# A change to a kernel

A Trainium2 kernel in raw Bass. Each change is traced through the code before it is run; then its result is given, and at the end why.

## The inputs

From the reference program:

~~~python
kernel_name = 'mk_macaron_d1_jaxref_r8_24dc01'
~~~

The reference program's inputs, by name, type and shape:

~~~text
L0_attn_x: float32 [4, 512, 128]
L0_attn_Wk: float32 [128, 128]
L0_attn_Wq: float32 [128, 128]
L0_attn_Wv: float32 [128, 128]
L0_attn_Wa: float32 [128, 128]
L0_attn_Wb: float32 [128, 128]
L0_ffn_Wqkv: float32 [6, 128, 3072]
L0_ffn_q_scale: float32 [6, 64]
L0_ffn_k_scale: float32 [6, 64]
L0_ffn_Wo: float32 [6, 1024, 128]
L0_ffn_ln_g: float32 [6, 128]
L0_ffn_ln_b: float32 [6, 128]
L0_ffn_W1: float32 [6, 128, 682]
L0_ffn_b1: float32 [6, 682]
L0_ffn_W2: float32 [6, 341, 128]
L0_ffn_b2: float32 [6, 128]
~~~

## The kernel

This version passes the check below.

~~~python
from contextlib import ExitStack
import concourse.bass as bass
from concourse import mybir
F32 = mybir.dt.float32
F32R = mybir.dt.float32r
BF16 = mybir.dt.bfloat16
ALU = mybir.AluOpType
ACT = mybir.ActivationFunctionType
AX_X = mybir.AxisListType.X
P = 128
B, S, D = 4, 512, 128
LAYERS, HEADS, DH, WIN = 6, 16, 64, 32
HALF = DH // 2
GH = P // HALF
GROUPS = HEADS // GH
TILES = S // P
WPT = P // WIN
PAIRS = HEADS // 2
FF = D * 4 * 2 // 3
CHUNKS = [(c, min(P, FF - c)) for c in range(0, FF, P)]
NC = len(CHUNKS)
ITERS = LAYERS * B
SPAN = P + WIN
QK_SCALE = 8.0
LN_EPS = 1e-5
NORM_EPS = 1e-12
MASKED = -1e30
VEC = 6 + 2 * NC + 1
def need(eng, sem, count):
    if not isinstance(count, int) or count > 0:
        eng.wait_ge(sem, count)
def macaron(nc, x_t, w_qk, w_v, w_o, w_1, w_2, vec, rot, mask, ident, a_w, sel, spread_sel, out):
    with ExitStack() as ctx:
        def sb(name, shape, dt=F32):
            return ctx.enter_context(nc.sbuf_tensor(name, shape, dt))
        def ps(name, shape):
            return ctx.enter_context(nc.psum_tensor(name, shape, F32))
        def sem(name):
            return ctx.enter_context(nc.semaphore(name))
        X = sb("X", [P, B, S])
        Z = sb("Z", [P, B, S])
        wqk = sb("wqk", [P, GROUPS, 4, P])
        wv = sb("wv", [P, HEADS * DH])
        wo = sb("wo", [P, PAIRS, D])
        w1 = sb("w1", [P, 2 * FF])
        w2 = sb("w2", [P, NC, D])
        attn_w = sb("attn_w", [P, 5, D])
        vecs = sb("vecs", [P, LAYERS, VEC])
        vqk = sb("vqk", [P, 4])
        vff = sb("vff", [P, VEC - 4])
        rotary = sb("rotary", [P, 4, S])
        cq, sq_, ck, sk = (rotary[:, i, :] for i in range(4))
        identity = sb("identity", [P, P])
        identity16 = sb("identity16", [P, P], BF16)
        mask16 = sb("mask16", [P, 2, 2 * GH * 2 * WIN], BF16)
        head_sel = sb("head_sel", [P, WIN])
        mean_w = sb("mean_w", [P, P])
        xs = sb("xs", [P, S])
        squares = sb("squares", [P, 4, S])
        sumsq = sb("sumsq", [P, 2, S])
        q_terms = sb("q_terms", [P, 4, S])
        k_terms = sb("k_terms", [P, 4, S])
        q_rotated = sb("q_rotated", [P, 2, 2, S])
        k_rotated = sb("k_rotated", [P, 2, S])
        k_normed = sb("k_normed", [P, 2, S])
        khat = sb("khat", [P, 2, GH, WIN + S])
        tok_sums = sb("tok_sums", [P, 2 * TILES, WIN])
        norm2 = sb("norm2", [P, 2 * TILES * GH])
        inv2 = sb("inv2", [P, 2 * TILES * GH])
        inv_q = sb("inv_q", [P, 2, TILES * GH])
        inv_k = sb("inv_k", [P, TILES, GH])
        k_split = sb("k_split", [P, TILES, WIN], F32R)
        turned = sb("turned", [P, TILES * WIN])
        k_rows = sb("k_rows", [P, TILES * WIN], F32R)
        ln_split = sb("ln_split", [P, TILES, WIN], F32R)
        ln_rows = sb("ln_rows", [P, TILES * WIN], F32R)
        row_sel = sb("row_sel", [P, WPT, P], F32R)
        row_max = sb("row_max", [P, TILES * GH])
        row_sum = sb("row_sum", [P, TILES * GH])
        inv_sum = sb("inv_sum", [P, TILES * GH])
        probs = sb("probs", [P, TILES * GH, 2 * WIN])
        probs_t = sb("probs_t", [P, TILES, GH, 2, WIN])
        band = sb("band", [P, TILES, GH, SPAN])
        V = sb("V", [P, TILES, HEADS * DH])
        heads_out = sb("heads_out", [P, PAIRS, S])
        z_mid = sb("z_mid", [P, S])
        z_shift = sb("z_shift", [P, S])
        centred = sb("centred", [P, S])
        ln_sq = sb("ln_sq", [P, S])
        ln_var = sb("ln_var", [P, TILES])
        ln_inv = sb("ln_inv", [P, TILES])
        ln_rstd = sb("ln_rstd", [P, TILES])
        ln_out = sb("ln_out", [P, S])
        ln_aff = sb("ln_aff", [P, S])
        gate = sb("gate", [P, NC, S])
        hidden = sb("hidden", [P, NC, S])
        primer = sb("primer", [P, 3])
        p4 = ps("p4", [P, 4, S])
        pq, pk = p4[:, 0:2, :], p4[:, 2:4, :]
        pS = ps("pS", [P, 2, S])
        pO = ps("pO", [P, S])
        pM = ps("pM", [P, S])
        consts_in, consts_cast, cleared = sem("consts_in"), sem("consts_cast"), sem("cleared")
        wqk_in = [sem(f"wqk_in{g}") for g in range(GROUPS)]
        wv_in, wo_in, wff_in = sem("wv_in"), sem("wo_in"), sem("wff_in")
        xs_ready = sem("xs_ready")
        q_proj, k_proj, squared, paired = sem("q_proj"), sem("k_proj"), sem("squared"), sem("paired")
        q_prod, k_prod, q_rot, k_rot = sem("q_prod"), sem("k_prod"), sem("q_rot"), sem("k_rot")
        summed, by_token, clamped, inverted, rooted = (
            sem("summed"), sem("by_token"), sem("clamped"), sem("inverted"), sem("rooted"))
        k_low, k_rowed, rstd_low, rstd_rowed = sem("k_low"), sem("k_rowed"), sem("rstd_low"), sem("rstd_rowed")
        k_turned, rstd_turned, n_turned = sem("k_turned"), sem("rstd_turned"), sem("n_turned")
        spread_k, k_norm, khat_in = sem("spread_k"), sem("k_norm"), sem("khat_in")
        scored, maxed, shifted, scaled, expd = (sem("scored"), sem("maxed"), sem("shifted"), sem("scaled"), sem("expd"))
        rows_summed, sums_inverted, normed = sem("rows_summed"), sem("sums_inverted"), sem("normed")
        transposed, placed, valued, o_saved = sem("transposed"), sem("placed"), sem("valued"), sem("o_saved")
        v_proj, v_saved = sem("v_proj"), sem("v_saved")
        vqk_set, vff_set = sem("vqk_set"), sem("vff_set")
        o_proj, z_mid_set, z_shifted = sem("o_proj"), sem("z_mid_set"), sem("z_shifted")
        mean_done, centred_set, ln_squared, var_done = (sem("mean_done"), sem("centred_set"), sem("ln_squared"), sem("var_done"))
        var_eps, var_inverted, rstd_set, rstd_spread = (sem("var_eps"), sem("var_inverted"), sem("rstd_set"), sem("rstd_spread"))
        ln_scaled, ln_done = sem("ln_scaled"), sem("ln_done")
        gates_up, values_up, gelu_done, hidden_set = (sem("gates_up"), sem("values_up"), sem("gelu_done"), sem("hidden_set"))
        ff_down, z_done = sem("ff_down"), sem("z_done")
        n_mean, n_centred, n_squared, n_var, n_eps, n_inv, n_rstd, n_low, n_rowed, n_spread, n_done = (
            sem("n_" + s) for s in ("mean", "centred", "squared", "var", "eps", "inv", "rstd", "low", "rowed", "spread", "done"))
        x_updated = sem("x_updated")
        a_kqv, a_k, a_v, a_q, a_ak, a_u, a_aks, a_us, a_scores, a_max, a_exp = (
            sem("a_" + s) for s in ("kqv", "k", "v", "q", "ak", "u", "aks", "us", "scores", "max", "exp"))
        a_sum, a_isum, a_norm, a_tr, a_trs, a_trd, a_out, a_done = (
            sem("a_" + s) for s in ("sum", "isum", "norm", "tr", "trs", "trd", "out", "done"))
        out_stored = sem("out_stored")
        block = ctx.enter_context(nc.Block())
        CONSTS = 8 * 16
        def has(g, back, prev, cur):
            return cur if g >= back else prev
        def batch(t, n):
            return t[:, bass.ds(n % B, 1), :].rearrange("p a s -> p (a s)")
        def emit(body, eng, n0):
            body(n0, prev=False, cur=True)
            with eng.Fori(n0 + 1, n0 + ITERS) as n:
                body(n, prev=True, cur=True)
            body(n0 + ITERS, prev=True, cur=False)
        @block.sync
        def _(sp):
            for dst, src in ((X[:], x_t), (vecs[:], vec), (rotary[:], rot), (identity[:], ident),
                             (squares[:, 0:2, :], mask), (head_sel[:], sel), (squares[:, 2, :], spread_sel),
                             (attn_w[:].rearrange("p a m -> p (a m)"), a_w)):
                sp.dma_start(dst, src).then_inc(consts_in, 16)
            def load_qk(layer, g):
                sp.dma_start(wqk[:, g, :, :].rearrange("p a m -> p (a m)"),
                             w_qk[bass.ds(layer, 1), g, :, :].rearrange("a p m -> p (a m)")).then_inc(wqk_in[g], 16)
            def load_v(layer):
                sp.dma_start(wv[:], w_v[bass.ds(layer, 1), :, :].rearrange("a p m -> p (a m)")).then_inc(wv_in, 16)
            def load_o(layer):
                sp.dma_start(wo[:].rearrange("p a m -> p (a m)"),
                             w_o[bass.ds(layer, 1), :, :].rearrange("a p m -> p (a m)")).then_inc(wo_in, 16)
            def load_ff(layer):
                sp.dma_start(w1[:], w_1[bass.ds(layer, 1), :, :].rearrange("a p m -> p (a m)")).then_inc(wff_in, 16)
                sp.dma_start(w2[:].rearrange("p a m -> p (a m)"),
                             w_2[bass.ds(layer, 1), :, :].rearrange("a p m -> p (a m)")).then_inc(wff_in, 16)
            for g in range(GROUPS):
                load_qk(0, g)
            load_v(0)
            load_o(0)
            load_ff(0)
            sp.wait_ge(cleared, 7)
            def spread(u):
                need(sp, k_norm, u + 1)
                for h in range(GH):
                    sp.dma_start(khat[HALF * h:HALF * (h + 1), :, h, WIN:],
                                 k_normed[HALF * h:HALF * (h + 1), :, :]).then_inc(khat_in, 16)
            def layer_loads(lay, first, last):
                for row in range(B):
                    for g in range(GROUPS):
                        spread(4 * (B * lay + row) + g)
                        if row == 0 and g == 3 and not first:
                            load_o(lay % LAYERS)
                        if row == 1 and g == 0 and not first:
                            load_ff(lay % LAYERS)
                        if row == B - 1 and not last:
                            load_qk((lay + 1) % LAYERS, g)
                            if g == 3:
                                load_v((lay + 1) % LAYERS)
            layer_loads(0, True, False)
            with sp.Fori(1, 2 * LAYERS - 1) as lay:
                layer_loads(lay, False, False)
            layer_loads(2 * LAYERS - 1, False, True)
            sp.wait_ge(x_updated, 2)
            sp.dma_start(out, X[:]).then_inc(out_stored, 16)
            sp.wait_ge(out_stored, 16)
        @block.tensor
        def _(pe):
            mm = nc.tensor.matmul
            pe.wait_ge(consts_in, CONSTS)
            pe.wait_ge(consts_cast, 3)
            pe.wait_ge(cleared, 7)
            def spread(rows):
                by_window = pM[:].rearrange("p (j q t) -> p j q t", j=TILES, q=WPT)
                for q in range(WPT):
                    last = mm(by_window[:, :, q, :], row_sel[:, q, :], rows[:], start=True, stop=True)
                return last
            def layer_norm(k, src):
                need(pe, n_done, k + 1)
                mm(pM[:], mean_w[:], src, start=True, stop=True).then_inc(n_mean, 1)
                need(pe, n_squared, k + 1)
                for j in range(TILES):
                    last = mm(pM[:, j:j + 1], ln_sq[:, P * j:P * (j + 1)], mean_w[:, 0:1], start=True, stop=True)
                last.then_inc(n_var, 1)
                need(pe, n_rowed, k + 1)
                spread(ln_rows).then_inc(n_spread, 1)
            def attention(b):
                wk_, wq_, wv_, wa_, wb_ = (attn_w[:, i, :] for i in range(5))
                need(pe, a_done, b + 1)
                mm(p4[:, 0, :], wk_, batch(Z, b), start=True, stop=True)
                mm(p4[:, 1, :], wq_, batch(Z, b), start=True, stop=True)
                mm(p4[:, 2, :], wv_, batch(Z, b), start=True, stop=True).then_inc(a_kqv, 1)
                need(pe, a_k, b + 1)
                mm(p4[:, 3, :], wa_, squares[:, 0, :], start=True, stop=True).then_inc(a_ak, 1)
                need(pe, a_v, b + 1)
                for j in range(TILES):
                    last = mm(pO[:, P * j:P * (j + 1)], squares[:, 2, P * j:P * (j + 1)], wb_, start=True, stop=True)
                last.then_inc(a_u, 1)
                need(pe, a_aks, b + 1)
                need(pe, a_q, b + 1)
                for i in range(TILES):
                    last = mm(p4[:, i, :], squares[:, 1, P * i:P * (i + 1)], squares[:, 3, :], start=True, stop=True)
                last.then_inc(a_scores, 1)
                need(pe, a_norm, b + 1)
                for j in range(TILES):
                    for i in range(TILES):
                        last = mm(p4[:, j, P * i:P * (i + 1)], q_terms[:, i, P * j:P * (j + 1)], identity[:],
                                  start=True, stop=True)
                last.then_inc(a_tr, 1)
                need(pe, a_trs, b + 1)
                need(pe, a_trd, b + 1)
                need(pe, a_us, b + 1)
                for j in range(TILES):
                    last = mm(pS[:, 0, :], sumsq[:, 0, P * j:P * (j + 1)], k_terms[:, j, :],
                              start=(j == 0), stop=(j == TILES - 1))
                last.then_inc(a_out, 1)
            def spread_keys(u):
                need(pe, k_rowed, u + 1)
                spread(k_rows).then_inc(spread_k, 1)
            def body(n, prev, cur, st):
                for g in range(GROUPS):
                    u = 4 * n + g
                    if cur:
                        need(pe, xs_ready, n + 1 + st)
                        need(pe, wqk_in[g], 16 * (n // B + 1))
                        need(pe, k_prod, u)
                        mm(pk[:, 0, :], wqk[:, g, 2, :], xs[:], start=True, stop=True)
                        mm(pk[:, 1, :], wqk[:, g, 3, :], xs[:], start=True, stop=True).then_inc(k_proj, 1)
                        if g in (1, 2):
                            spread_keys(u - 1)
                        need(pe, q_prod, u)
                        mm(pq[:, 0, :], wqk[:, g, 0, :], xs[:], start=True, stop=True)
                        mm(pq[:, 1, :], wqk[:, g, 1, :], xs[:], start=True, stop=True).then_inc(q_proj, 1)
                    def values(pair):
                        need(pe, o_saved, 2 * (u - 3) + pair)
                        if pair == 0:
                            need(pe, placed, u - 2)
                            need(pe, v_saved, 2 * TILES * (n + 1 if g == 3 else n))
                        for hh in range(2):
                            h = 2 * pair + hh
                            feat = (GH * ((g - 3) % GROUPS) + h) * DH
                            for j in range(TILES):
                                wide = min(SPAN, S - P * j)
                                last = mm(pO[DH * hh:DH * (hh + 1), P * j:P * j + wide],
                                          V[:, j, feat:feat + DH], band[:, j, h, 0:wide],
                                          start=(j == 0), stop=(j == TILES - 1), skip_group_check=True)
                        last.then_inc(valued, 1)
                    def scores(half):
                        qr = q_rotated[:, (g - 1) % 2, :, :]
                        mm(pS[:, half, :], identity16[:], mask16[:, half, :], start=True, stop=False,
                           skip_group_check=True)
                        for j in range(2):
                            cols = j * GH * 2 * WIN
                            for ab in range(2):
                                for q in range(WPT):
                                    w = WPT * (2 * half + j) + q
                                    last = mm(pS[WIN * q:WIN * (q + 1), half, cols:cols + GH * 2 * WIN],
                                              qr[:, ab, WIN * w:WIN * (w + 1)],
                                              khat[:, ab, :, WIN * w:WIN * (w + 2)],
                                              start=False, stop=(ab == 1), skip_group_check=True)
                        return last
                    if has(g, 3, prev, cur):
                        values(0)
                    if g == 3 and prev:
                        need(pe, ln_squared, n)
                        need(pe, centred_set, n)
                        for j in range(TILES):
                            last = mm(pM[:, j:j + 1], ln_sq[:, P * j:P * (j + 1)], mean_w[:, 0:1], start=True, stop=True)
                        last.then_inc(var_done, 1)
                    if has(g, 3, prev, cur):
                        values(1)
                    if cur:
                        need(pe, paired, 2 * u + 2)
                        need(pe, k_norm, u)
                        if g == 0:
                            need(pe, z_done, n)
                        if g == 3 and prev:
                            need(pe, var_eps, n)
                        if g == 3 and not prev:
                            need(pe, v_saved, 2 * TILES * (n + 1))
                        for qk in range(2):
                            by_window = sumsq[:, qk, :].rearrange("p (j q t) -> p j q t", j=TILES, q=WPT)
                            for q in range(WPT):
                                last = mm(pM[WIN * q:WIN * (q + 1), P * qk:P * (qk + 1)], head_sel[:],
                                          by_window[:, :, q, :], start=True, stop=True, skip_group_check=True)
                        last.then_inc(summed, 1)
                    if has(g, 1, prev, cur):
                        need(pe, shifted, u - 1)
                        need(pe, q_rot, u)
                        need(pe, khat_in, 16 * GH * u)
                        scores(0)
                    if g == 3 and prev:
                        need(pe, rstd_rowed, n)
                        if cur:
                            need(pe, by_token, u + 1)
                        spread(ln_rows).then_inc(rstd_spread, 1)
                    if has(g, 1, prev, cur):
                        scores(1).then_inc(scored, 1)
                    if cur:
                        if g == 3 and prev:
                            need(pe, ln_scaled, n)
                        if g >= 2:
                            spread_keys(u)
                    if g == 2 and prev:
                        need(pe, wo_in, 16 * ((n - 1) // B + 1))
                        need(pe, o_saved, 8 * n)
                        for i in range(PAIRS):
                            last = mm(pO[:], wo[:, i, :], heads_out[:, i, :], start=(i == 0), stop=(i == PAIRS - 1))
                        last.then_inc(o_proj, 1)
                    if g == 2 and cur:
                        need(pe, wv_in, 16 * (n // B + 1))
                        need(pe, k_norm, u + 1)
                        for c in range(2 * TILES):
                            j, half = divmod(c, 2)
                            if c == 1 and prev:
                                need(pe, z_mid_set, n)
                            if c >= 2:
                                need(pe, v_saved, 2 * TILES * n + c - 1)
                            mm((pM if c % 2 == 0 else pO)[:], xs[:, P * j:P * (j + 1)], wv[:, S * half:S * (half + 1)],
                               start=True, stop=True).then_inc(v_proj, 1)
                    if g == 2 and prev:
                        need(pe, z_shifted, n)
                        if cur:
                            need(pe, v_saved, 2 * TILES * (n + 1))
                        mm(pM[:], mean_w[:], z_shift[:], start=True, stop=True).then_inc(mean_done, 1)
                    if g == 3 and prev:
                        need(pe, ln_done, n)
                        need(pe, wff_in, 32 * ((n - 1) // B + 1))
                        for c, bank in enumerate((pq[:, 0, :], pq[:, 1, :], pk[:, 0, :])):
                            if cur:
                                need(pe, q_prod if c < 2 else k_prod, u + 1)
                            f, m = CHUNKS[c]
                            mm(bank[0:m, :], w1[:, FF + f:FF + f + m], ln_aff[:], start=True, stop=True)\
                                .then_inc(gates_up, 1)
                        need(pe, o_saved, 2 * (u - 3) + 2 if cur else 8 * n)
                        if cur:
                            need(pe, k_norm, u + 1)
                        for c, bank in enumerate((pk[:, 1, :], pM[:], pO[:])):
                            f, m = CHUNKS[c]
                            mm(bank[0:m, :], w1[:, f:f + m], ln_aff[:], start=True, stop=True).then_inc(values_up, 1)
                        need(pe, hidden_set, NC * n)
                        for c in range(NC):
                            m = CHUNKS[c][1]
                            last = mm(pM[:], w2[0:m, c, :], hidden[0:m, c, :], start=(c == 0), stop=(c == NC - 1))
                        last.then_inc(ff_down, 1)
            with pe.Fori(0, B) as b:
                layer_norm(b, batch(X, b))
            emit(lambda n, prev, cur: body(n, prev, cur, 0), pe, 0)
            pe.wait_ge(x_updated, 1)
            with pe.Fori(0, B) as b:
                layer_norm(B + b, batch(X, b))
            pe.wait_ge(n_done, 2 * B + 1)
            with pe.Fori(0, B) as b:
                attention(b)
            pe.wait_ge(a_done, B + 1)
            with pe.Fori(0, B) as b:
                layer_norm(2 * B + b, batch(X, b))
            emit(lambda n, prev, cur: body(n, prev, cur, 1), pe, ITERS)
        @block.scalar
        def _(act):
            run = nc.scalar.activation
            act.wait_ge(cleared, 7)
            def root_rstd():
                run(ln_split[:, :, 0:GH], ln_inv[:].unsqueeze(2).to_broadcast([P, TILES, GH]), ACT.Sqrt)
                return run(ln_rstd[:], ln_inv[:], ACT.Sqrt)
            def layer_norm(k):
                need(act, n_centred, k + 1)
                run(ln_sq[:], centred[:], ACT.Square).then_inc(n_squared, 1)
                need(act, n_inv, k + 1)
                root_rstd().then_inc(n_rstd, 1)
            def attention(b):
                need(act, a_kqv, b + 1)
                run(squares[:, 0, :], p4[:, 0, :], ACT.Copy).then_inc(a_k, 1)
                run(squares[:, 2, :], p4[:, 2, :], ACT.Copy).then_inc(a_v, 1)
                need(act, a_ak, b + 1)
                run(squares[:, 3, :], p4[:, 3, :], ACT.Copy).then_inc(a_aks, 1)
                need(act, a_max, b + 1)
                for i in range(TILES):
                    last = run(q_terms[:, i, :], p4[:, i, :], ACT.Exp, bias=row_max[:, i:i + 1])
                last.then_inc(a_exp, 1)
                need(act, a_tr, b + 1)
                run(k_terms[:, 0:2, :], p4[:, 0:2, :], ACT.Copy).then_inc(a_trs, 1)
            def shift_in(n, n_ready):
                need(act, z_done, n_ready + 1)
                run(xs[0:D // 2, :], batch(Z, n)[0:D // 2, :], ACT.Copy)
                run(xs[D // 2:D, 1:S], batch(Z, n)[D // 2:D, 0:S - 1], ACT.Copy).then_inc(xs_ready, 1)
            def body(n, prev, cur):
                for g in range(GROUPS):
                    u = 4 * n + g
                    g3 = (g - 3) % GROUPS
                    def save_values(pair):
                        need(act, valued, 2 * (u - 3) + pair + 1)
                        run(heads_out[:, 2 * g3 + pair, :], pO[:], ACT.Copy).then_inc(o_saved, 1)
                    def place():
                        need(act, transposed, u - 1)
                        need(act, valued, 2 * (u - 2))
                        for q in range(WPT):
                            rows = slice(WIN * q, WIN * (q + 1))
                            run(band[rows, :, :, WIN * q:WIN * (q + 1)], probs_t[rows, :, :, 1, :], ACT.Copy)
                        for q in range(1, WPT):
                            rows = slice(WIN * q, WIN * (q + 1))
                            run(band[WIN * (q - 1):WIN * q, :, :, WIN * q:WIN * (q + 1)],
                                probs_t[rows, :, :, 0, :], ACT.Copy)
                        run(band[P - WIN:P, 0:TILES - 1, :, P:SPAN], probs_t[0:WIN, 1:TILES, :, 0, :], ACT.Copy)\
                            .then_inc(placed, 1)
                    if cur:
                        need(act, k_proj, u + 1)
                        need(act, paired, 2 * u - 1)
                        run(squares[:, 0:2, :], pk, ACT.Square).then_inc(squared, 1)
                        need(act, q_proj, u + 1)
                        need(act, paired, 2 * u)
                        run(squares[:, 2:4, :], pq, ACT.Square).then_inc(squared, 1)
                    if g == 3 and cur:
                        need(act, v_proj, 2 * TILES * (n + 1))
                        shift_in(n + 1, n - 1)
                    if has(g, 3, prev, cur):
                        if g == 3:
                            need(act, o_proj, n)
                        save_values(0)
                    if has(g, 2, prev, cur):
                        need(act, scaled, u - 1)
                        run(probs[:], probs[:], ACT.Exp, scale=QK_SCALE).then_inc(expd, 1)
                    if has(g, 3, prev, cur):
                        save_values(1)
                    if g == 3 and prev:
                        need(act, var_inverted, n)
                        root_rstd().then_inc(rstd_set, 1)
                    if cur:
                        need(act, inverted, u + 1)
                        need(act, scaled, u - 1)
                        need(act, k_rowed, u)
                        keys = inv2[:, TILES * GH:].rearrange("p (j h) -> p j h", h=GH)
                        run(k_split[:, :, 0:GH], keys, ACT.Sqrt)
                        run(inv_k[:], keys, ACT.Sqrt)
                        run(inv_q[:, g % 2, :], inv2[:, 0:TILES * GH], ACT.Sqrt).then_inc(rooted, 1)
                    if has(g, 2, prev, cur) and g < 3:
                        place()
                    if g == 2 and cur:
                        need(act, valued, 8 * n)
                        for c in range(2 * TILES):
                            j, half = divmod(c, 2)
                            need(act, v_proj, 2 * TILES * n + c + 1)
                            run(V[:, j, S * half:S * (half + 1)], (pM if c % 2 == 0 else pO)[:], ACT.Copy)\
                                .then_inc(v_saved, 1)
                    if g == 2 and prev:
                        need(act, centred_set, n)
                        run(ln_sq[:], centred[:], ACT.Square).then_inc(ln_squared, 1)
                    if g == 3 and prev:
                        need(act, ln_scaled, n)
                        need(act, z_done, n)
                        run(ln_aff[:], ln_out[:], ACT.Identity, bias=vff[:, 1:2]).then_inc(ln_done, 1)
                        for c, bank in enumerate((pq[:, 0, :], pq[:, 1, :], pk[:, 0, :])):
                            m = CHUNKS[c][1]
                            need(act, gates_up, NC * (n - 1) + c + 1)
                            run(gate[0:m, c, :], bank[0:m, :], ACT.Gelu, bias=vff[0:m, 3 + NC + c:4 + NC + c])\
                                .then_inc(gelu_done, 1)
                    if has(g, 2, prev, cur) and g == 3:
                        place()
            with act.Fori(0, B) as b:
                layer_norm(b)
            act.wait_ge(n_done, B + 1)
            shift_in(0, 0)
            emit(body, act, 0)
            with act.Fori(0, B) as b:
                layer_norm(B + b)
            with act.Fori(0, B) as b:
                attention(b)
            with act.Fori(0, B) as b:
                layer_norm(2 * B + b)
            act.wait_ge(n_done, 3 * B + 1)
            shift_in(ITERS, ITERS)
            emit(body, act, ITERS)
        @block.vector
        def _(dve):
            v = nc.vector
            v.memset(khat[:], 0.0).then_inc(cleared, 1)
            v.memset(band[:], 0.0).then_inc(cleared, 1)
            v.memset(xs[:], 0.0).then_inc(cleared, 1)
            v.memset(z_shift[:], 0.0).then_inc(cleared, 1)
            v.memset(mean_w[:], 1.0 / D).then_inc(cleared, 1)
            v.memset(k_split[:].bitcast(F32), 0.0).then_inc(cleared, 1)
            v.memset(ln_split[:].bitcast(F32), 0.0).then_inc(cleared, 1)
            for i, primed in enumerate((z_done, n_done, a_done)):
                v.memset(primer[:, i:i + 1], 0.0).then_inc(primed, 1)
            dve.wait_ge(consts_in, CONSTS)
            v.tensor_copy(identity16[:], identity[:]).then_inc(consts_cast, 1)
            v.tensor_copy(mask16[:], squares[:, 0:2, :]).then_inc(consts_cast, 1)
            v.tensor_copy(row_sel[:].rearrange("p q m -> p (q m)"), squares[:, 2, :]).then_inc(consts_cast, 1)
            dve.wait_ge(cleared, 7)
            def rows_of(split, value, rows, low, turned_, count):
                v.tensor_tensor(split[:, :, GH:2 * GH], value, split[:, :, 0:GH].bitcast(F32), ALU.subtract)\
                    .then_inc(low, 1)
                need(dve, low, count)
                v.transpose(turned[:], split[:].bitcast(F32).rearrange("p j r -> p (j r)")).then_inc(turned_, 1)
                need(dve, turned_, count)
                return v.tensor_copy(rows[:], turned[:])
            def layer_norm(k, src, dst):
                need(dve, n_mean, k + 1)
                need(dve, n_done, k + 1)
                v.tensor_tensor(centred[:], src, pM[:], ALU.subtract).then_inc(n_centred, 1)
                need(dve, n_var, k + 1)
                v.tensor_scalar(ln_var[:], pM[:, 0:TILES], LN_EPS, None, ALU.add).then_inc(n_eps, 1)
                need(dve, n_eps, k + 1)
                v.reciprocal(ln_inv[:], ln_var[:]).then_inc(n_inv, 1)
                need(dve, n_rstd, k + 1)
                rows_of(ln_split, ln_rstd[:].unsqueeze(2).to_broadcast([P, TILES, GH]), ln_rows, n_low, n_turned, k + 1)\
                    .then_inc(n_rowed, 1)
                need(dve, n_spread, k + 1)
                v.tensor_tensor(dst, centred[:], pM[:], ALU.mult).then_inc(n_done, 1)
            def attention(b):
                need(dve, a_kqv, b + 1)
                v.tensor_copy(squares[:, 1, :], p4[:, 1, :]).then_inc(a_q, 1)
                need(dve, a_u, b + 1)
                v.tensor_copy(sumsq[:, 0, :], pO[:]).then_inc(a_us, 1)
                need(dve, a_scores, b + 1)
                v.tensor_reduce(row_max[:, 0:TILES], p4[:], AX_X, ALU.max, negate=True).then_inc(a_max, 1)
                need(dve, a_exp, b + 1)
                v.reduce_sum(row_sum[:, 0:TILES], q_terms[:], AX_X).then_inc(a_sum, 1)
                need(dve, a_sum, b + 1)
                v.reciprocal(inv_sum[:, 0:TILES], row_sum[:, 0:TILES]).then_inc(a_isum, 1)
                need(dve, a_isum, b + 1)
                v.tensor_tensor(q_terms[:], q_terms[:], inv_sum[:, 0:TILES].unsqueeze(2).to_broadcast([P, TILES, S]),
                                ALU.mult).then_inc(a_norm, 1)
                need(dve, a_tr, b + 1)
                v.tensor_copy(k_terms[:, 2:4, :], p4[:, 2:4, :]).then_inc(a_trd, 1)
                need(dve, a_out, b + 1)
                v.tensor_tensor(batch(X, b), batch(X, b), pS[:, 0, :], ALU.add).then_inc(a_done, 1)
            def body(n, prev, cur, st):
                if cur:
                    need(dve, k_prod, 4 * n)
                    layer = n // B - LAYERS * st
                    v.tensor_copy(vqk[:], vecs[:, bass.ds(layer, 1), 0:4].rearrange("p a c -> p (a c)"))\
                        .then_inc(vqk_set, 1)
                    need(dve, vqk_set, n + 1)
                for g in range(GROUPS):
                    u = 4 * n + g
                    def terms(dst, src, vcol, cos, sin, which=(0, 1, 2, 3)):
                        for i in which:
                            half, table = ((0, cos), (1, sin), (1, cos), (0, sin))[i]
                            last = v.scalar_tensor_tensor(out=dst[:, i, :], in0=src[:, half, :],
                                                          scalar=vqk[:, vcol + half:vcol + half + 1], in1=table,
                                                          op0=ALU.mult, op1=ALU.mult)
                        return last
                    if cur:
                        need(dve, squared, 2 * u + 1)
                        need(dve, k_rot, u)
                        terms(k_terms, pk, 2, ck, sk).then_inc(k_prod, 1)
                    if has(g, 2, prev, cur):
                        need(dve, expd, u - 1)
                        v.reduce_sum(row_sum[:], probs[:], AX_X).then_inc(rows_summed, 1)
                        need(dve, rows_summed, u - 1)
                        v.reciprocal(inv_sum[:], row_sum[:]).then_inc(sums_inverted, 1)
                    if g == 3 and prev:
                        need(dve, var_done, n)
                        v.tensor_scalar(ln_var[:], pM[:, 0:TILES], LN_EPS, None, ALU.add).then_inc(var_eps, 1)
                        need(dve, var_eps, n)
                        v.reciprocal(ln_inv[:], ln_var[:]).then_inc(var_inverted, 1)
                    if cur:
                        need(dve, summed, u + 1)
                        need(dve, clamped, u)
                        v.transpose(tok_sums[:].rearrange("p a b -> p (a b)"), pM[:, 0:2 * P]).then_inc(by_token, 1)
                        need(dve, by_token, u + 1)
                        need(dve, inverted, u)
                        v.tensor_scalar(norm2[:].rearrange("p (a h) -> p a h", h=GH), tok_sums[:, :, 0:GH],
                                        NORM_EPS ** 2, None, ALU.max).then_inc(clamped, 1)
                        need(dve, clamped, u + 1)
                        need(dve, rooted, u)
                        v.reciprocal(inv2[:], norm2[:]).then_inc(inverted, 1)
                        need(dve, squared, 2 * u + 2)
                        need(dve, q_rot, u)
                        terms(q_terms, pq, 0, cq, sq_, (0, 1))
                        need(dve, rooted, u + 1)
                        need(dve, spread_k, u)
                        rows_of(k_split, inv_k[:], k_rows, k_low, k_turned, u + 1).then_inc(k_rowed, 1)
                        terms(q_terms, pq, 0, cq, sq_, (2, 3)).then_inc(q_prod, 1)
                    if g == 3 and prev:
                        need(dve, rstd_set, n)
                        rows_of(ln_split, ln_rstd[:].unsqueeze(2).to_broadcast([P, TILES, GH]), ln_rows, rstd_low, rstd_turned, n)\
                            .then_inc(rstd_rowed, 1)
                    if has(g, 2, prev, cur):
                        need(dve, normed, u - 1)
                        need(dve, placed, u - 2)
                        v.transpose(probs_t[:].rearrange("p j h b t -> p (j h b t)"),
                                    probs[:].rearrange("p r s -> p (r s)")).then_inc(transposed, 1)
                    if g == 3 and prev:
                        need(dve, rstd_spread, n)
                        v.scalar_tensor_tensor(out=ln_out[:], in0=centred[:], scalar=vff[:, 0:1], in1=pM[:],
                                               op0=ALU.mult, op1=ALU.mult).then_inc(ln_scaled, 1)
                    if has(g, 1, prev, cur):
                        need(dve, scored, u)
                        scores = pS[:].rearrange("p b (r s) -> p (b r) s", s=2 * WIN)
                        v.reduce_max(row_max[:], scores, AX_X).then_inc(maxed, 1)
                        need(dve, maxed, u)
                        need(dve, transposed, u - 1)
                        v.tensor_tensor(probs[:], scores, row_max[:].unsqueeze(2).to_broadcast([P, TILES * GH, 2 * WIN]),
                                        ALU.subtract).then_inc(shifted, 1)
                    if cur:
                        need(dve, spread_k, u + 1)
                        need(dve, k_rot, u + 1)
                        need(dve, khat_in, 16 * GH * u)
                        v.tensor_tensor(k_normed[:], k_rotated[:], pM[:].unsqueeze(1).to_broadcast([P, 2, S]),
                                        ALU.mult).then_inc(k_norm, 1)
                    if g == 2 and prev:
                        need(dve, z_done, n)
                        layer = (n - 1) // B - LAYERS * st
                        v.tensor_copy(vff[:], vecs[:, bass.ds(layer, 1), 4:].rearrange("p a c -> p (a c)"))\
                            .then_inc(vff_set, 1)
                        need(dve, o_proj, n)
                        v.tensor_tensor(z_mid[:], batch(Z, n - 1), pO[:], ALU.add).then_inc(z_mid_set, 1)
                        need(dve, z_mid_set, n)
                        v.tensor_copy(z_shift[0:D // 2, :], z_mid[0:D // 2, :])
                        v.tensor_copy(z_shift[D // 2:D, 1:S], z_mid[D // 2:D, 0:S - 1]).then_inc(z_shifted, 1)
                        need(dve, z_shifted, n)
                        need(dve, mean_done, n)
                        v.tensor_tensor(centred[:], z_shift[:], pM[:], ALU.subtract).then_inc(centred_set, 1)
                    if g == 3 and prev:
                        need(dve, vff_set, n)
                        for c, bank in enumerate((pk[:, 1, :], pM[:], pO[:])):
                            m = CHUNKS[c][1]
                            need(dve, gelu_done, NC * (n - 1) + c + 1)
                            need(dve, values_up, NC * (n - 1) + c + 1)
                            v.scalar_tensor_tensor(out=hidden[0:m, c, :], in0=bank[0:m, :], scalar=vff[0:m, 3 + c:4 + c],
                                                   in1=gate[0:m, c, :], op0=ALU.add, op1=ALU.mult)\
                                .then_inc(hidden_set, 1)
                        need(dve, ff_down, n)
                        v.scalar_tensor_tensor(out=batch(Z, n - 1), in0=pM[:], scalar=vff[:, 2:3], in1=z_mid[:],
                                               op0=ALU.add, op1=ALU.add).then_inc(z_done, 1)
            with dve.Fori(0, B) as b:
                layer_norm(b, batch(X, b), batch(Z, b))
            dve.wait_ge(n_done, B + 1)
            emit(lambda n, prev, cur: body(n, prev, cur, 0), dve, 0)
            dve.wait_ge(z_done, ITERS + 1)
            v.scalar_tensor_tensor(out=X[:], in0=Z[:], scalar=0.5, in1=X[:], op0=ALU.mult, op1=ALU.add)\
                .then_inc(x_updated, 1)
            dve.wait_ge(x_updated, 1)
            with dve.Fori(0, B) as b:
                layer_norm(B + b, batch(X, b), batch(Z, b))
            with dve.Fori(0, B) as b:
                attention(b)
            dve.wait_ge(a_done, B + 1)
            with dve.Fori(0, B) as b:
                layer_norm(2 * B + b, batch(X, b), batch(Z, b))
            dve.wait_ge(n_done, 3 * B + 1)
            emit(lambda n, prev, cur: body(n, prev, cur, 1), dve, ITERS)
            dve.wait_ge(z_done, 2 * ITERS + 1)
            v.scalar_tensor_tensor(out=X[:], in0=Z[:], scalar=0.5, in1=X[:], op0=ALU.mult, op1=ALU.add)\
                .then_inc(x_updated, 1)
        @block.gpsimd
        def _(pool):
            tt = nc.gpsimd.tensor_tensor
            def body(n, prev, cur):
                for g in range(GROUPS):
                    u = 4 * n + g
                    if has(g, 2, prev, cur):
                        need(pool, shifted, u - 1)
                        need(pool, rooted, u - 1)
                        tt(probs[:], probs[:], inv_q[:, g % 2, :].unsqueeze(2).to_broadcast([P, TILES * GH, 2 * WIN]),
                           ALU.mult).then_inc(scaled, 1)
                    if cur:
                        for i, qk in enumerate((1, 0)):
                            need(pool, squared, 2 * u + i + 1)
                            need(pool, summed, u)
                            tt(sumsq[:, qk, :], squares[:, 2 * i, :], squares[:, 2 * i + 1, :], ALU.add)\
                                .then_inc(paired, 1)
                        need(pool, k_prod, u + 1)
                        need(pool, k_norm, u)
                        tt(k_rotated[:, 0, :], k_terms[:, 0, :], k_terms[:, 1, :], ALU.subtract)
                        tt(k_rotated[:, 1, :], k_terms[:, 2, :], k_terms[:, 3, :], ALU.add).then_inc(k_rot, 1)
                    if has(g, 2, prev, cur):
                        need(pool, sums_inverted, u - 1)
                        tt(probs[:], probs[:], inv_sum[:].unsqueeze(2).to_broadcast([P, TILES * GH, 2 * WIN]), ALU.mult)\
                            .then_inc(normed, 1)
                    if cur:
                        need(pool, q_prod, u + 1)
                        need(pool, scored, u - 1)
                        qr = q_rotated[:, g % 2, :, :]
                        tt(qr[:, 0, :], q_terms[:, 0, :], q_terms[:, 1, :], ALU.subtract)
                        tt(qr[:, 1, :], q_terms[:, 2, :], q_terms[:, 3, :], ALU.add).then_inc(q_rot, 1)
            emit(body, pool, 0)
            pool.wait_ge(a_done, B + 1)
            emit(body, pool, ITERS)
def kernel(**inputs):
    import numpy as np
    import concourse.bacc as bacc
    from concourse.bass_utils import run_bass_kernel_spmd
    a = {k: np.asarray(x) for k, x in inputs.items()}
    f = lambda name: a["L0_ffn_" + name]
    w = f("Wqkv").reshape(LAYERS, D, 3, GROUPS, GH, 2, HALF)
    vec = np.zeros((P, LAYERS, VEC), np.float32)
    for c, name in ((0, "q_scale"), (2, "k_scale")):
        halves = f(name).reshape(LAYERS, 2, HALF).transpose(2, 0, 1)
        vec[:, :, c:c + 2] = np.tile(halves, (GH, 1, 1))
    vec[:, :, 4], vec[:, :, 5], vec[:, :, 6] = f("ln_g").T, f("ln_b").T, f("b2").T
    b1 = f("b1")
    w2 = np.zeros((LAYERS, P, NC, D), np.float32)
    for c, (at, m) in enumerate(CHUNKS):
        vec[0:m, :, 7 + c] = b1[:, at:at + m].T
        vec[0:m, :, 7 + NC + c] = b1[:, FF + at:FF + at + m].T
        w2[:, 0:m, c] = f("W2")[:, at:at + m]
    half = np.arange(0, DH, 2, dtype=np.float32)
    inv_freq = (1.0 / np.float32(10000.0) ** (half / np.float32(DH))).astype(np.float32)
    t = np.arange(S, dtype=np.float32)
    angle = (inv_freq[:, None] * t[None, :]).astype(np.float32)
    base = ((half + np.float32(0.4 * DH)) / np.float32(1.4 * DH)).astype(np.float32)
    scale = (base[:, None] ** ((t - S // 2) / (WIN // 2))[None, :]).astype(np.float32)
    cos, sin = np.cos(angle), np.sin(angle)
    rot = np.stack([cos * scale, sin * scale, cos * (1 / scale), sin * (1 / scale)], 1).astype(np.float32)
    rot = np.tile(rot, (GH, 1, 1))
    r, s = np.arange(P)[:, None] % WIN, np.arange(2 * WIN)[None, :]
    allowed = (s >= r) & (s <= r + WIN)
    mask = np.where(allowed, 0.0, MASKED).astype(np.float32)[:, None, None, :]
    mask = np.broadcast_to(mask, (P, TILES, GH, 2 * WIN)).copy()
    mask[0:WIN, 0, :, 0:WIN] = MASKED
    sel = (np.arange(P)[:, None] // HALF == np.arange(WIN)[None, :]).astype(np.float32)
    row = np.arange(P)[:, None] % WIN
    spread_sel = (row < 2 * GH) & (row % GH == np.arange(P)[None, :] // HALF)
    spread_sel = np.stack([spread_sel & (np.arange(P)[:, None] // WIN == q) for q in range(WPT)], 1)
    arrays = {
        "x_t": a["L0_attn_x"].transpose(2, 0, 1),
        "w_qk": w[:, :, 0:2].transpose(0, 3, 1, 2, 5, 4, 6).reshape(LAYERS, GROUPS, D, 4 * P),
        "w_v": f("Wqkv")[:, :, 2 * HEADS * DH:],
        "w_o": f("Wo").reshape(LAYERS, PAIRS, P, D).transpose(0, 2, 1, 3).reshape(LAYERS, P, PAIRS * D),
        "w_1": f("W1"),
        "w_2": w2.reshape(LAYERS, P, NC * D),
        "vec": vec,
        "rot": rot,
        "mask": mask.reshape(P, 2, S),
        "ident": np.eye(P, dtype=np.float32),
        "a_w": np.concatenate([a["L0_attn_W" + c].T for c in "kqvab"], 1),
        "sel": sel,
        "spread_sel": spread_sel.reshape(P, WPT * P).astype(np.float32),
    }
    arrays = {k: np.ascontiguousarray(x) for k, x in arrays.items()}
    nc = bacc.Bacc("TRN2", target_bir_lowering=False, num_devices=1)
    args = {k: nc.dram_tensor(k + "_dram", x.shape, F32, kind="ExternalInput").ap() for k, x in arrays.items()}
    out = nc.dram_tensor("out_dram", (P, B, S), F32, kind="ExternalOutput").ap()
    macaron(nc, **args, out=out)
    r = run_bass_kernel_spmd(nc, [{k + "_dram": x for k, x in arrays.items()}], core_ids=[0])
    return np.ascontiguousarray(r.results[0]["out_dram"].transpose(1, 2, 0))
~~~

## The check

Each version is built for the chip and then run in the instruction-level simulator with its race detector on. The run must end, and the outputs must be finite and agree with the reference within bounds. A version can fail by a data race, a semaphore race, a deadlock, NaN or inf, wrong values, a read of memory that it has not written, or a refusal by the build. The simulator fills memory that was never written with NaN and refuses most reads of bytes that still belong to an earlier tile.

## Change 1, to the kernel above

~~~diff
--- before.py
+++ after.py
@@ -16,6 +16,8 @@
 TILES = S // P
 WPT = P // WIN
 PAIRS = HEADS // 2
+V_COLS = GH * DH
+V_CHUNKS = (2, 2, 4, 0)
 FF = D * 4 * 2 // 3
 CHUNKS = [(c, min(P, FF - c)) for c in range(0, FF, P)]
 NC = len(CHUNKS)
@@ -252,6 +254,7 @@
                         mm(pk[:, 0, :], wqk[:, g, 2, :], xs[:], start=True, stop=True)
                         mm(pk[:, 1, :], wqk[:, g, 3, :], xs[:], start=True, stop=True).then_inc(k_proj, 1)
                         if g in (1, 2):
+                            need(pe, v_saved, 2 * u)
                             spread_keys(u - 1)
                         need(pe, q_prod, u)
                         mm(pq[:, 0, :], wqk[:, g, 0, :], xs[:], start=True, stop=True)
@@ -260,7 +263,7 @@
                         need(pe, o_saved, 2 * (u - 3) + pair)
                         if pair == 0:
                             need(pe, placed, u - 2)
-                            need(pe, v_saved, 2 * TILES * (n + 1 if g == 3 else n))
+                            need(pe, v_saved, 2 * u - 4)
                         for hh in range(2):
                             h = 2 * pair + hh
                             feat = (GH * ((g - 3) % GROUPS) + h) * DH
@@ -301,8 +304,7 @@
                             need(pe, z_done, n)
                         if g == 3 and prev:
                             need(pe, var_eps, n)
-                        if g == 3 and not prev:
-                            need(pe, v_saved, 2 * TILES * (n + 1))
+                        need(pe, v_saved, 2 * u + 2 if g == 3 else 2 * u)
                         for qk in range(2):
                             by_window = sumsq[:, qk, :].rearrange("p (j q t) -> p j q t", j=TILES, q=WPT)
                             for q in range(WPT):
@@ -332,21 +334,29 @@
                         for i in range(PAIRS):
                             last = mm(pO[:], wo[:, i, :], heads_out[:, i, :], start=(i == 0), stop=(i == PAIRS - 1))
                         last.then_inc(o_proj, 1)
-                    if g == 2 and cur:
+                    if g < 3 and cur:
                         need(pe, wv_in, 16 * (n // B + 1))
-                        need(pe, k_norm, u + 1)
-                        for c in range(2 * TILES):
-                            j, half = divmod(c, 2)
-                            if c == 1 and prev:
+                        if g == 2:
+                            need(pe, k_norm, u + 1)
+                        else:
+                            need(pe, by_token, u + 1)
+                            if has(g, 3, prev, cur):
+                                need(pe, o_saved, 2 * (u - 3) + 2)
+                        for c in range(V_CHUNKS[g]):
+                            if c == 1 and g == 2 and prev:
                                 need(pe, z_mid_set, n)
                             if c >= 2:
-                                need(pe, v_saved, 2 * TILES * n + c - 1)
-                            mm((pM if c % 2 == 0 else pO)[:], xs[:, P * j:P * (j + 1)], wv[:, S * half:S * (half + 1)],
-                               start=True, stop=True).then_inc(v_proj, 1)
+                                need(pe, v_saved, 2 * u + c - 1)
+                            for jj in range(2):
+                                j = 2 * (c % 2) + jj
+                                heads = V_COLS * (g + c // 2)
+                                last = mm((pM if c % 2 == 0 else pO)[:, V_COLS * jj:V_COLS * (jj + 1)],
+                                          xs[:, P * j:P * (j + 1)], wv[:, heads:heads + V_COLS], start=True, stop=True)
+                            last.then_inc(v_proj, 1)
                     if g == 2 and prev:
                         need(pe, z_shifted, n)
                         if cur:
-                            need(pe, v_saved, 2 * TILES * (n + 1))
+                            need(pe, v_saved, 2 * u + 4)
                         mm(pM[:], mean_w[:], z_shift[:], start=True, stop=True).then_inc(mean_done, 1)
                     if g == 3 and prev:
                         need(pe, ln_done, n)
@@ -436,7 +446,7 @@
                         need(act, paired, 2 * u)
                         run(squares[:, 2:4, :], pq, ACT.Square).then_inc(squared, 1)
                     if g == 3 and cur:
-                        need(act, v_proj, 2 * TILES * (n + 1))
+                        need(act, v_proj, 2 * u + 2)
                         shift_in(n + 1, n - 1)
                     if has(g, 3, prev, cur):
                         if g == 3:
@@ -460,12 +470,13 @@
                         run(inv_q[:, g % 2, :], inv2[:, 0:TILES * GH], ACT.Sqrt).then_inc(rooted, 1)
                     if has(g, 2, prev, cur) and g < 3:
                         place()
-                    if g == 2 and cur:
-                        need(act, valued, 8 * n)
-                        for c in range(2 * TILES):
-                            j, half = divmod(c, 2)
-                            need(act, v_proj, 2 * TILES * n + c + 1)
-                            run(V[:, j, S * half:S * (half + 1)], (pM if c % 2 == 0 else pO)[:], ACT.Copy)\
+                    if g < 3 and cur:
+                        need(act, valued, 2 * u - 6 if g < 2 else 2 * u - 4)
+                        for c in range(V_CHUNKS[g]):
+                            j, heads = 2 * (c % 2), V_COLS * (g + c // 2)
+                            need(act, v_proj, 2 * u + c + 1)
+                            run(V[:, j:j + 2, heads:heads + V_COLS],
+                                (pM if c % 2 == 0 else pO)[:].rearrange("p (j f) -> p j f", j=2), ACT.Copy)\
                                 .then_inc(v_saved, 1)
                     if g == 2 and prev:
                         need(act, centred_set, n)
~~~

### Trace

1. Hunks in order.
 - Constants: `V_COLS` = 4·64 = 256, `V_CHUNKS = (2, 2, 4, 0)`, 8 chunks per `n` as before.
 - PE, `spread_keys(u - 1)` at g 1 and 2: new wait on `v_saved` 2u; bank pM.
 - PE, `values`: the `v_saved` wait becomes `2 * u - 4`; bank pO, reads V and band.
 - PE, head sums: the `not prev` wait becomes `2 * u + 2 if g == 3 else 2 * u`; bank pM.
 - PE, V projection: now in g 0, 1 and 2, two token tiles by 256 columns per chunk; banks pM and pO; semaphores `by_token`, `o_saved`, `v_proj`.
 - PE, mean matmul: wait `2 * u + 4`.
 - ACT, `shift_in`: `v_proj` 2u+2; buffer xs.
 - ACT, V copies: spread over g 0 to 2, wait on `valued`, 3-D operands.

2. Counts. With u = 4n+g, chunks add 2, 2, 4, 0. At the start of g=0 the total is 8n = 2u; of g=1, 8n+2 = 2u; of g=2, 8n+4 = 2u; after g=2, 8n+8. So `need(act, v_proj, 2 * u + c + 1)` is exact for all chunks, and at g=3 `2 * u + 2` is 8n+8. The mean wait at g=2, 2(4n+2)+4, is also 8n+8. The counts agree.

3. Chunk coverage. At g=0, c=0 and 1 give column 0 with tiles 0,1 then 2,3. At g=1 the columns start at 256. At g=2, c=0,1 give 512 and c=2,3 give 768. All 4 tiles × 1024 columns are written once per `n`. PE output columns `V_COLS * jj` span 0 to 511 fp32, one 2 KiB bank; ACT's rearranged read takes the same order. The two matmuls per bank both use start and stop on disjoint columns; no sum continues across them, so clearing the bits costs nothing.

4. Does V hold its group before `values` reads it? `values` at u handles unit u-3. At g=3, n=0: group 0, wait 2·3-4 = 2, which are the two g=0 chunks. At g=0, n=1 (u=4): group 1, wait 4. At u=5: group 2, wait 6. At u=6: group 3, wait 8. In the tail, u=96 to 98, the waits are 188, 190, 192 out of 192. V's data is ready each time.

5. Is V overwritten before its last reader? ACT waits `2 * u - 6 if g < 2 else 2 * u - 4` on `valued`. At u=4, 2 covers unit 0 (group 0). At u=5, 4 covers unit 1. At u=6, 8 covers unit 3 (group 3), and group 2 with it. All covered.

6. pM in the new places. In g=0 chunk 0 overwrites the head sums; `need(pe, by_token, u + 1)` follows DVE's transpose out of pM. The next pM writer is `spread_keys(u - 1)` in g=1, behind `v_saved` 2u, that is both g=0 chunks. The same holds for g=1 to g=2. At g=3, head sums wait 2u+2 = 8n+8, after all g=2 copies. When `prev` holds, `var_done` matmuls write pM earlier at g=3, but the mean matmul at g=2 had already waited 8n+8. pM closes.

7. pO in g 0 and 1. Chunk 1 follows `need(pe, o_saved, 2 * (u - 3) + 2)` when values ran. On the next unit, `values(0)` at g=1 or 2 writes pO; PE has passed `v_saved` 2u at the `spread_keys` line above it. At g=2 with `prev`, chunk 1 waits `z_mid_set` n, after DVE read the o_proj result. These are ordered.

8. pO at g=3. The last pO use in g=2 is chunk c=3, which ACT reads for `v_saved` 8n+8. Next on PE at g=3 come the key and query projections, then `values(0)`, writing pO. Which wait holds `values(0)` until ACT has read chunk 3? The former line asked `2 * TILES * (n + 1)` at g=3, 8n+8; it now asks 2u-4 = 8n+2. For trips with `prev`, the mean matmul's `need(pe, v_saved, 2 * u + 4)` stands between, so those trips are covered.

9. The first trip has `prev=False`, n=0. The mean block is `if g == 2 and prev`, so it is absent. PE at g=2: chunk 2 waits `v_saved` 5, chunk 3 waits `v_saved` 6, then chunk 3 is issued to pO with `v_proj` 8. At u=3 PE waits: `xs_ready` 1, `wqk_in[3]` 16, `k_prod` 3, `q_prod` 3, `o_saved` 2(u-3) = 0 (skipped), `placed` 1, `v_saved` 2. The `v_saved` wait is already passed.

10. Could another of those imply ACT's copy of chunk 3? `placed` 1 comes from ACT's `place()` at g=2, which sits before the V copy loop on ACT's stream. `k_prod` 3 and `q_prod` 3 come from DVE for unit 2, needing `squared` up to 6 and `rooted` 3, both incremented before that loop too. `wqk_in` comes from the initial loads. None carries the eighth copy. The stronger wait, `need(pe, v_saved, 2 * u + 2 ...)`, precedes the head sums, after both `values(0)` and `values(1)`, too late. So `values(0)` writes pO partitions 0 to 63 with only the intervening projections between it and chunk 3, while ACT reads all of pO for that chunk. Nothing orders the pair.

11. The Trainium skill's PSUM page says a TensorE write and a ScalarE read of one bank and quadrant at once raise a collision, and that bank access must be guarded by semaphore. The intervening fp32 projections take time but are no order. The same gap recurs at n = 24, u=99: `o_saved` 192 and the other waits likewise do not include the last copy.

12. Remaining places. xs is rewritten at g=3 after `v_proj` 8n+8. wv reload follows `k_norm` of g=3, after the last projection. For deadlock: PE's V chunks at g=0 need `by_token` and saved values; ACT reaches V copies after `place()`, whose inputs predate unit u's `spread_keys`; no cycle. ACT's PSUM read and SBUF write are legal with 128 partitions and 3-D patterns.

13. Weighing: the counts, V contents and pM all hold, and no cycle was found. The one open pair is PE's `values(0)` into pO at g=3 of each first trip against ACT's copy of V chunk 3. It is unordered on every schedule, and a race detector should flag it in the first layer before any output is compared. The forecast is a data race on bank pO.

Verdict before the run: it fails with a data race (chance of passing: 4 in 100).

### Result

The version failed with a data race.

~~~text
PsumBankConflict: PSUM bank conflict (core 0): Activation READ(pO) and the earlier PE WRITE(pO) both use PSUM bank 6, partitions 0-31, and nothing orders them: the earlier instruction is PE instruction #176 and engine Activation is only synchronized with PE instructions through #168.
Prior Instruction I-633 :  PE Matmult out=[dt.float32@pO_set+384:[[512, 64], [1, 128]]] in=[dt.float32@band_set+1920:[[2560, 128], [1, 128]], dt.float32@V_set+3072:[[4096, 128], [1, 64]]] start_tensor_calc=False stop_tensor_calc=True tile_size=(128, 64) tile_position=(0, 0) 
Current Instruction I-2405 : ACT Activation wait:S[v_proj]>=8 out=[dt.float32@V_set+2816:[[4096, 128], [1024, 2], [1, 256]]] in=[dt.float32@pO_set:[[512, 128], [1, 512]], 0, 1, 0] func=ActivationFunctionType.Copy  update:S[v_saved]++1
~~~

## Trying a fix

Step 10 found it: PE's write is `values(0)`'s last head-0 tile (`V_set+3072`, `pO_set+384`); Activation's read is chunk 3's copy (`V_set+2816`, `v_proj` 8). At g=3, `2 * u - 4` must become 2u+2, the eighth copy, before pO's first overwrite.

~~~diff
--- before.py
+++ after.py
@@ -264,5 +264,5 @@
                         if pair == 0:
                             need(pe, placed, u - 2)
-                            need(pe, v_saved, 2 * u - 4)
+                            need(pe, v_saved, 2 * u + 2 if g == 3 else 2 * u - 4)
                         for hh in range(2):
                             h = 2 * pair + hh
~~~

At g=3, 2u+2 is 8n+8, so `values(0)` follows the copy of chunk 3 at n=0 and n=24 alike; trips with `prev` have already waited for that count. Units at g 0 to 2 keep their wait, and `spread_keys` or `hidden_set` orders pO there. ACT's copies at g=2 need nothing that PE issues at g=3, so no cycle appears. The remaining risk is a second conflict that the first one hid. Chance of passing: 91 in 100.

The patched version passed the check.

The pass bears out the missing wait; the version was not run on a chip. The patch cures the fault. It gives up only PE's early start on `values(0)` in the two first trips, and shows no other place to mend. The forecast's "`spread_keys` or `hidden_set` orders pO there" is too wide: at g 1 and 2 of each tail trip, neither wait comes between pO's previous use and `values(0)`, and `o_saved` orders pO.

## Why change 1 failed

The deciding rule comes from the message and from the Trainium skill's PSUM page: two engines on one bank and quadrant must be ordered. The replaced line asked for all 8n+8 copies at g=3, so one wait guarded both V's contents and pO's release; change 1 kept only the first.

That page measures a TensorE write beside a ScalarE read as a collision, with mostly wrong data for the reader, so on a chip an overlap of the two would raise that error and could leave wrong values in V (not run).

The trace in hindsight. The forecast of a data race on pO was right. Steps 9 and 10 decided it.

One detail is false. Step 10 says "`values(0)` writes pO partitions 0 to 63"; its loop `for hh in range(2)` writes `DH * hh:DH * (hh + 1)` for both values of hh, so 0 to 127. The finding does not depend on it. The recurrence at n=24, u=99 in step 11 follows from the code (the wait is 194 against 200), but the failing run stopped at the first trip; the patched version asks 200 there.

To carry over. When a semaphore wait that guarded both a buffer's contents and a PSUM bank's release is lowered to the contents' count, recheck the bank's last reader separately, and on first trips where a `prev` block and its wait are absent.
